# Eighth end tile of every fourth edge step moved to a separate buffer, with half of those tiles fetched row by row from the sync queue

A Trainium2 kernel in raw Bass, reviewed for correctness before it was run.

## The reference

~~~python
import numpy as np
import jax
import jax.numpy as jnp
def _softmax(x, axis=-1):
    return jax.nn.softmax(x, axis=axis)
def _gelu(x):
    return jax.nn.gelu(x, approximate=True)
def _silu(x):
    return jax.nn.silu(x)
def _sigmoid(x):
    return jax.nn.sigmoid(x)
def _layernorm(x, axis=-1, eps=1e-05):
    m = jnp.mean(x, axis=axis, keepdims=True)
    v = jnp.var(x, axis=axis, keepdims=True)
    return (x - m) / jnp.sqrt(v + eps)
def _scatter_add(tgt, idx, src, axis=0):
    return tgt.at[idx].add(src)
def _segment_sum(src, seg, n):
    return jax.ops.segment_sum(src, seg, n)
kernel_name = 'mk_gnn_preln_d1_gnn_r32_8821ce'
def setup_inputs(seed: int=0):
    np.random.seed(seed)
    _w = jnp.asarray
    def _rec_inputs():
        import jax
        import jax.numpy as jnp
        _gk = jax.random.key(seed)
        x = -0.000202 + 1 * jax.random.normal(jax.random.fold_in(_gk, 1), (50000, 128), jnp.float32)
        src = jax.random.randint(jax.random.fold_in(_gk, 2), (25000,), 0, 50000, jnp.int32)
        dst = jnp.minimum((50000 * jax.random.uniform(jax.random.fold_in(_gk, 3), (25000,)) ** 2.0).astype(jnp.int32), 49999)
        _o = jnp.argsort(dst, stable=True)
        src = src[_o]
        dst = dst[_o]
        edge_attr_32 = 0.000196303 + 1.00016 * jax.random.normal(jax.random.fold_in(_gk, 11), (25000, 32), jnp.float32)
        return (x, src, dst, edge_attr_32)
    x, src, dst, edge_attr_32 = _rec_inputs()
    def _L0_gnn_setup():
        import jax, jax.numpy as jnp
        import numpy as np
        N = 50000
        E = 25000
        NODE_DIM = 128
        EDGE_DIM = 32
        HIDDEN = 128
        def _linear_params(key, fan_in, fan_out):
            kw, kb = jax.random.split(key)
            bound = 1.0 / np.sqrt(fan_in)
            W = jax.random.uniform(kw, (fan_in, fan_out), minval=-bound, maxval=bound, dtype=jnp.float32)
            b = jax.random.uniform(kb, (fan_out,), minval=-bound, maxval=bound, dtype=jnp.float32)
            return (W, b)
        key = jax.random.key(seed)
        ks = jax.random.split(key, 7)
        h = jax.random.normal(ks[0], (N, NODE_DIM), dtype=jnp.float32)
        edge_index = jax.random.randint(ks[1], (2, E), 0, N, dtype=jnp.int64)
        edge_attr = jax.random.normal(ks[2], (E, EDGE_DIM), dtype=jnp.float32)
        Wm1, bm1 = _linear_params(ks[3], 2 * NODE_DIM + EDGE_DIM, HIDDEN)
        Wm2, bm2 = _linear_params(ks[4], HIDDEN, HIDDEN)
        Wu1, bu1 = _linear_params(ks[5], NODE_DIM + HIDDEN, HIDDEN)
        Wu2, bu2 = _linear_params(ks[6], HIDDEN, NODE_DIM)
        return {'h': h, 'edge_attr': edge_attr, 'Wm1': Wm1, 'bm1': bm1, 'Wm2': Wm2, 'bm2': bm2, 'Wu1': Wu1, 'bu1': bu1, 'Wu2': Wu2, 'bu2': bu2, 'edge_index': edge_index}
    _L0_gnn_all = _L0_gnn_setup()
    _L0_gnn_in = {k: v for k, v in _L0_gnn_all.items() if k in ('Wm1', 'bm1', 'Wm2', 'bm2', 'Wu1', 'bu1', 'Wu2', 'bu2')}
    del _L0_gnn_all
    return {'x': x, 'src': src, 'dst': dst, 'edge_attr_32': edge_attr_32, 'L0_gnn_Wm1': _L0_gnn_in['Wm1'], 'L0_gnn_bm1': _L0_gnn_in['bm1'], 'L0_gnn_Wm2': _L0_gnn_in['Wm2'], 'L0_gnn_bm2': _L0_gnn_in['bm2'], 'L0_gnn_Wu1': _L0_gnn_in['Wu1'], 'L0_gnn_bu1': _L0_gnn_in['bu1'], 'L0_gnn_Wu2': _L0_gnn_in['Wu2'], 'L0_gnn_bu2': _L0_gnn_in['bu2']}
def reference(x, src, dst, edge_attr_32, L0_gnn_Wm1, L0_gnn_bm1, L0_gnn_Wm2, L0_gnn_bm2, L0_gnn_Wu1, L0_gnn_bu1, L0_gnn_Wu2, L0_gnn_bu2):
    import jax
    import jax.numpy as jnp
    def _L0_gnn_ref(h, edge_attr, Wm1, bm1, Wm2, bm2, Wu1, bu1, Wu2, bu2, edge_index):
        import jax, jax.numpy as jnp
        import numpy as np
        N = 50000
        E = 25000
        NODE_DIM = 128
        EDGE_DIM = 32
        HIDDEN = 128
        def _linear_params(key, fan_in, fan_out):
            kw, kb = jax.random.split(key)
            bound = 1.0 / np.sqrt(fan_in)
            W = jax.random.uniform(kw, (fan_in, fan_out), minval=-bound, maxval=bound, dtype=jnp.float32)
            b = jax.random.uniform(kb, (fan_out,), minval=-bound, maxval=bound, dtype=jnp.float32)
            return (W, b)
        src = edge_index[0]
        dst = edge_index[1]
        msg_input = jnp.concatenate([h[src], h[dst], edge_attr], axis=-1)
        x = jax.nn.relu(msg_input @ Wm1 + bm1)
        messages = jax.nn.relu(x @ Wm2 + bm2)
        agg = jax.ops.segment_sum(messages, dst, num_segments=N)
        update_input = jnp.concatenate([h, agg], axis=-1)
        u = jax.nn.relu(update_input @ Wu1 + bu1)
        h_new = h + (u @ Wu2 + bu2)
        return h_new
    edge_index = jnp.stack([src, dst])
    h = jnp.maximum(_layernorm(x, axis=-1), 0.0)
    x = x + _L0_gnn_ref(h, edge_attr_32, L0_gnn_Wm1, L0_gnn_bm1, L0_gnn_Wm2, L0_gnn_bm2, L0_gnn_Wu1, L0_gnn_bu1, L0_gnn_Wu2, L0_gnn_bu2, edge_index)
    return x
_drawn_inputs = setup_inputs
def setup_inputs(seed=0):
    import zlib
    import numpy as np
    out = dict(_drawn_inputs(seed))
    spreads = {}
    factors = {'edge_attr_32': 8.0,
     'L0_gnn_Wm1': 6.792,
     'L0_gnn_bm1': 25.389,
     'L0_gnn_Wm2': 4.96,
     'L0_gnn_bm2': 33.164,
     'L0_gnn_bu1': 6.228,
     'L0_gnn_bu2': 4.107}
    for name, (base, spread) in spreads.items():
        noise = np.random.default_rng([zlib.crc32(name.encode()), seed]).standard_normal(out[name].shape)
        drawn = base * np.exp(spread * noise) if base else spread * noise
        out[name] = jnp.asarray(drawn.astype(out[name].dtype))
    for name, factor in factors.items():
        out[name] = (out[name] * factor).astype(out[name].dtype)
    return out
~~~

## The kernel before

This version passed the check below.

Parts that the change does not touch are left out, as marked.

~~~python
from contextlib import ExitStack
import numpy as np
import concourse.bass as bass
from concourse import mybir
F32 = mybir.dt.float32
F32R = mybir.dt.float32r
I32 = mybir.dt.int32
ALU = mybir.AluOpType
ACT = mybir.ActivationFunctionType
AX_X = mybir.AxisListType.X
P = 128
N, E, D, DE = 50000, 25000, 128, 32
W = 4 * P
STEPS = -(-E // W)
ET = 4 * STEPS
SPARE = 3
GROUPS = -(-N // W)
LAST = N - W
NEW = (GROUPS - 1) * W
EPS = 1e-5
STAT = 10
TABLE = 18
AHEAD = 3
assert GROUPS == 2 * STEPS and (NEW - LAST) % 4 == 0
def run_steps(eng, total, first, last, unroll, body):
    first, last = -(-first // unroll) * unroll, last // unroll * unroll
    for s in range(first):
        body(s, s % unroll, s // unroll)
    with eng.Fori(first // unroll, last // unroll) as use:
        for slot in range(unroll):
            body(use * unroll + slot, slot, use)
    for s in range(last, total):
        body(s, s % unroll, s // unroll)
def at_least(s, k):
    return not isinstance(s, int) or s >= k
def below(s, k):
    return not isinstance(s, int) or s < k
def build(nc, x, ends, dst_rows, dst_cols, edge_t, wm1, bm1, wm2, bm2, wu1, bu1, wu2, bu2, out):
    with ExitStack() as ctx:
        def sb(name, shape, dt=F32, on=ctx):
            return on.enter_context(nc.sbuf_tensor(name, shape, dt))
        def ps(name, shape, dt=F32):
            return ctx.enter_context(nc.psum_tensor(name, shape, dt))
        def sem(name):
            return ctx.enter_context(nc.semaphore(name))
        hu_d = nc.dram_tensor("hu_scratch", (GROUPS, P, W), F32).ap()
        xh_d = nc.dram_tensor("xh_scratch", (GROUPS, P, W), F32).ap()
        ext_d = nc.dram_tensor("extremes_scratch", (2, ET), F32).ap()
        rng_d = nc.dram_tensor("ranges_scratch", (GROUPS, 2), I32).ap()
        w_src, w_dst, w_msg = sb("w_src", [P, D]), sb("w_dst", [P, D]), sb("w_msg", [P, D])
# ... lines 51 to 57 left out
        place, ones = sb("place", [P, 4]), sb("ones", [P, 1])
        ranges = sb("ranges", [1, GROUPS * 2], I32)
        msgs = sb("msgs", [P, ET + SPARE, D])
        hu_i, xh_i = sb("hu_i", [P, 4, W]), sb("xh_i", [P, 4, W])
        ht = sb("ht", [P, 2, 4, W])
        xh_o = sb("xh_o", [P, 2, 2, W])
        banks = [ps(f"bank{i}", [P, W]) for i in range(8)]
        s_w = sem("weights_loaded")
        s_idx = sem("indices_loaded")
        s_cst = sem("constants_made")
        s_pre = sem("table_steps")
        s_ext = sem("extremes_moved")
        s_rng = sem("ranges_moved")
        s_xn = [sem(f"nodes_loaded{i}") for i in range(4)]
        s_ed = [sem(f"edges_loaded{i}") for i in range(4)]
        s_xg = [sem(f"ends_gathered{i}") for i in range(4)]
        s_last = [sem(f"last_ends_gathered{t}") for t in range(8)]
        s_made = sem("gathers_issued")
        s_stat = sem("stat")
        s_sd = sem("sd_ready")
        s_zv = sem("z_by_vector")
        s_za = sem("z_by_scalar")
        s_xs, s_xh = sem("x_and_h_summed"), sem("xh_ready")
        s_tre, s_trn = sem("ends_transposed"), sem("nodes_transposed")
        s_hte, s_htn = sem("ht_of_ends_ready"), sem("ht_of_nodes_ready")
        s_hus, s_hu = sem("wh_summed"), sem("wh_ready")
        s_m1, s_m2, s_msg = sem("m1_summed"), sem("m2_summed"), sem("msg_summed")
        s_m1t, s_m2t, s_msgs = sem("m1t_ready"), sem("m2t_ready"), sem("msgs_ready")
        s_sto = [sem(f"scratch_stored{i}") for i in range(2)]
        s_ldh = [sem(f"hu_loaded{i}") for i in range(4)]
# ... lines 88 to 100 left out
        def load_hu(sp, g, slot):
            sp.dma_start(hu_i[:, slot, :], hu_d[g]).then_inc(s_ldh[slot], 16)
        def load_xh(sp, g, slot):
            sp.dma_start(xh_i[:, slot, :], xh_d[g]).then_inc(s_ldx[slot], 16)
        class EdgeTiles:
            def __init__(self, eng, name):
                self.eng = eng
                self.regs = [eng.alloc_register(f"{name}_range{i}") for i in range(8)]
                self.count = eng.alloc_register(f"{name}_count")
                self.in_pair = [eng.alloc_register(f"{name}_in_pair{i}") for i in range(2)]
            def begin(self):
                self.eng.reg_mov(self.count, 0)
# ... lines 113 to 119 left out
            def wait_for_slot(self, pair):
                count = self.in_pair[pair]
                self.eng.wait_ge(s_used[pair], self.eng.snap(count, min_val=1, max_val=GROUPS * ET))
                self.eng.reg_add(count, count, 1)
            def visit(self, g, slot, regular, more, before=None):
                eng = self.eng
                if slot == 0 and at_least(g, 1):
# ... lines 127 to 133 left out
                with eng.If(hi > lo + 2):
                    more(lo + 2, 8 + slot, None)
                    with eng.If(hi > lo + 3):
                        with eng.Fori(lo + 3, hi, 4) as k:
                            more(k, 12, 0)
                            more(k + 1, 13, 0)
                            with eng.If(hi > k + 2):
                                more(k + 2, 14, 1)
                                more(k + 3, 15, 1)
                regular(lo + 1, 2 * slot + 1, 1)
        with ExitStack() as one:
            xg = sb("xg", [P, 4, 8, D], on=one)
            xn = sb("xn", [P, 4, 8, D], on=one)
            zn = sb("zn", [P, 2, 8, D], on=one)
            edge = sb("edge", [DE, 4, W], on=one)
            ident = sb("ident", [P, P], on=one)
            ends_all = sb("ends_all", [P, STEPS, 8], I32, on=one)
            dst_i = sb("dst_i", [P, ET + SPARE], I32, on=one)
            minus_i = sb("minus_i", [P, GROUPS], I32, on=one)
            rows_i = sb("rows_i", [ET // 2, 2, P], I32, on=one)
            ext = sb("ext", [ET // 2, 2, 2], on=one)
            base_i = sb("base_i", [GROUPS, 1], I32, on=one)
            first, last = sb("first", [GROUPS, 1], on=one), sb("last", [GROUPS, 1], on=one)
            lo_f, hi_f = sb("lo_f", [GROUPS, 1], on=one), sb("hi_f", [GROUPS, 1], on=one)
            rng_i = sb("rng_i", [GROUPS, 2], I32, on=one)
            bn = sb("bn", [P, 2, 16, 6], on=one)
            pair, diff = sb("pair", [P, 16, 2], on=one), sb("diff", [P, 16], on=one)
            sq, var, sd = (sb(n, [P, 16], on=one) for n in ("sq", "var", "sd"))
            r0, r1, r2 = (sb(n, [P, 16], on=one) for n in ("r0", "r1", "r2"))
            eps = sb("eps", [P, 1], on=one)
            rstd, shift = (sb(n, [P, 2, 16], on=one) for n in ("rstd", "shift"))
            m1t, m2t = sb("m1t", [P, W], on=one), sb("m2t", [P, W], on=one)
            spare = zn[:, 0, :, :].rearrange("p t d -> p (t d)")
            ext_all = spare[:, 0:2 * ET].rearrange("p (a k) -> p a k", a=2)
            up_f, down_f = spare[:, 2 * ET:3 * ET], spare[:, 3 * ET:4 * ET]
            spare = zn[:, 1, :, :].rearrange("p t d -> p (t d)")[0:GROUPS]
            reaches, hit = spare[:, 0:ET], spare[:, ET:2 * ET]
            ahead, behind = spare[:, 2 * ET:3 * ET], spare[:, 3 * ET:4 * ET]
            rows_f = xh_o[0:ET // 2, 0, 0, 0:2 * P].rearrange("q (k e) -> q k e", k=2)
            node_i = xh_o[:, 0, 1, :].bitcast(I32)
            up_i, down_i = xh_o[:, 1, 0, 0:ET].bitcast(I32), xh_o[:, 1, 0, ET:2 * ET].bitcast(I32)
            p_tr, (p_m1, p_m2, p_msg, p_hu) = banks[0:4], banks[4:8]
            def load_nodes(eng, s, slot):
                if below(s, STEPS - 1):
                    eng.dma_start(xn[:, slot].rearrange("p (h j) d -> p h (j d)", h=2),
                                  x[bass.ds(s * 2 * W, 2 * W), :].rearrange("(h p j) d -> p h (j d)", h=2, p=P)
                                  ).then_inc(s_xn[slot], 16)
                else:
                    for h, row in enumerate((s * 2 * W, LAST)):
                        eng.dma_start(xn[:, slot, 4 * h:4 * h + 4],
                                      x[row:row + W, :].rearrange("(p j) d -> p j d", p=P)).then_inc(s_xn[slot], 16)
            def load_edges(eng, s, slot):
                eng.dma_start(edge[:, slot], edge_t[:, bass.ds(s * W, W)]).then_inc(s_ed[slot], 16)
            def store_hu(eng, s, half):
                eng.wait_ge(s_htn, 2 * (s + 1))
                eng.wait_ge(s_hu, 2 * (s + 1))
                eng.dma_start(hu_d[bass.ds(2 * s, 2)].rearrange("g p f -> p g f"), ht[:, half, 2:4]
                              ).then_inc(s_sto[half], 16)
            def store_xh(eng, s, half):
                eng.wait_ge(s_xh, 2 * (s + 1))
                eng.dma_start(xh_d[bass.ds(2 * s, 2)].rearrange("g p f -> p g f"), xh_o[:, half]
                              ).then_inc(s_sto[half], 16)
            def sync_1(sp):
                sp.dma_start(ends_all[:], ends).then_inc(s_idx, 16)
                sp.dma_start(rows_i[:], dst_rows).then_inc(s_ext, 16)
                load_nodes(sp, 0, 0)
                sp.dma_start(dst_i[:], dst_cols).then_inc(s_ext, 16)
                sp.dma_start(b_m1[:], bm1).then_inc(s_w, 16)
                sp.dma_start(b_m2[:], bm2).then_inc(s_w, 16)
                sp.dma_start(b_u1[:], bu1).then_inc(s_w, 16)
                sp.wait_ge(s_pre, 3)
                for a in range(2):
                    sp.dma_start(ext_d[a].rearrange("(q k) -> q k", k=2), ext[:, a, :]).then_inc(s_ext, 16)
                load_nodes(sp, 1, 1)
                load_edges(sp, 0, 0)
                sp.wait_ge(s_ext, 64)
                for a in range(2):
                    sp.dma_start(ext_all[:, a, :], ext_d[a].partition_broadcast(P)).then_inc(s_ext, 16)
                for to, of in ((w_src, wm1[0:D]), (w_dst, wm1[D:2 * D]), (w_edge, wm1[2 * D:2 * D + DE]), (w_msg, wm2),
                               (w_ua, wu1[D:2 * D])):
                    sp.dma_start(to[:], of).then_inc(s_w, 16)
                load_edges(sp, 1, 1)
                load_nodes(sp, 2, 2)
                load_edges(sp, 2, 2)
                load_nodes(sp, 3, 3)
                load_edges(sp, 3, 3)
                for to, of in ((w_uh, wu1[0:D]), (w_out, wu2), (b_out, bu2)):
                    sp.dma_start(to[:], of).then_inc(s_w, 16)
                sp.wait_ge(s_pre, TABLE)
                sp.dma_start(rng_d, rng_i[:]).then_inc(s_rng, 16)
                sp.wait_ge(s_rng, 16)
                sp.dma_start(ranges[:], rng_d.rearrange("(o g) c -> o (g c)", o=1)).then_inc(s_rng, 16)
                for half in range(2):
                    sp.wait_ge(s_sto[half], 32)
                for t in range(8):
                    sp.wait_ge(s_last[t], 16)
                for g in range(4):
                    load_hu(sp, g, g)
                    load_xh(sp, g, g)
                store_hu(sp, STEPS - 1, (STEPS - 1) % 2)
                store_xh(sp, STEPS - 1, (STEPS - 1) % 2)
            def gpsimd_1(pool, tiles):
                pool.iota(base_i[:], [[0, 1]], base=0, channel_multiplier=W).then_inc(s_cst, 1)
                pool.iota(up_i, [[1, ET]], base=1, channel_multiplier=0).then_inc(s_cst, 1)
                pool.iota(down_i, [[-1, ET]], base=ET, channel_multiplier=0).then_inc(s_cst, 1)
                pool.iota(node_i, [[1, 4], [4, P]], base=0, channel_multiplier=0).then_inc(s_cst, 1)
                pool.iota(minus_i[:], [[-W, GROUPS]], base=0, channel_multiplier=0).then_inc(s_cst, 1)
                pool.memset(ident[:], 0.0).then_inc(s_cst, 1)
                pool.memset(msgs[:, ET:, :], 0.0).then_inc(s_cst, 1)
                pool.memset(eps[:], EPS).then_inc(s_cst, 1)
                pool.wait_ge(s_idx, 16)
                for s in range(STEPS):
                    slot, use = s % 4, s // 4
                    if s >= 4:
                        pool.wait_ge(s_tre, 2 * (s - 3))
                    for t in range(8):
                        n = 8 * s + t
                        if n >= AHEAD:
                            pool.wait_ge(s_made, n - AHEAD + 1)
                        pool.indirect_dma_start(
                            xg[:, slot, t, :], None, x,
                            bass.IndirectOffsetOnAxis(ap=ends_all[:, s, t:t + 1], axis=0), engine_sem=s_made
                            ).then_inc(s_xg[slot] if s < STEPS - 1 else s_last[t], 16)
                    if s == 0:
                        pool.wait_ge(s_cst, 6)
                        pool.affine_select(out=ident[:], in_=ident[:], compare_op=ALU.not_equal, fill=1.0, base=0,
                                           pattern=[[-1, P]], channel_multiplier=1).then_inc(s_cst, 1)
            def start_table(dve, did):
                dve.wait_ge(s_ext, 32)
                did(dve.tensor_copy(rows_f, rows_i[:]))
                did(dve.tensor_reduce(ext[:, 0, :], rows_f, AX_X, ALU.min), False)
                did(dve.tensor_reduce(ext[:, 1, :], rows_f, AX_X, ALU.max), False)
                did(dve.tensor_copy(dst_f[:], dst_i[:]), False)
                dve.wait_ge(s_cst, 5)
                did(dve.tensor_copy(node[:], node_i), False)
# ... lines 269 to 271 left out
                did(dve.memset(minus_base[:, GROUPS - 1:GROUPS], -float(LAST)), False)
                did(dve.tensor_scalar(first[:], base_i[:], float(LAST), None, ALU.min), False)
                did(dve.tensor_scalar(last[:], base_i[:], float(LAST), float(W - 1), ALU.min, ALU.add))
            def finish_table(dve, did):
                dve.wait_ge(s_ext, 96)
                did(dve.tensor_scalar(reaches, ext_all[0:GROUPS, 1, :], first[:], None, ALU.is_ge))
                did(dve.scalar_tensor_tensor(out=hit, in0=ext_all[0:GROUPS, 0, :], scalar=last[:],
                                             in1=reaches, op0=ALU.is_le, op1=ALU.mult))
# ... lines 280 to 282 left out
                did(dve.tensor_reduce(lo_f[:], behind, AX_X, ALU.max))
                did(dve.tensor_scalar(r0[0:GROUPS, 0:1], lo_f[:], 2.0, None, ALU.max))
                dve.tensor_scalar(rng_i[:, 0:1], r0[0:GROUPS, 0:1], -1.0, float(ET), ALU.mult, ALU.add)
                did(dve.tensor_scalar(r1[0:GROUPS, 0:1], r0[0:GROUPS, 0:1], -1.0, float(ET + 2), ALU.mult, ALU.add))
                did(dve.tensor_tensor(rng_i[:, 1:2], r1[0:GROUPS, 0:1], hi_f[:], ALU.max))
            def vector_1(dve, tiles):
                steps = [0]
                def did(ins, wait=True):
                    steps[0] += 1
                    ins.then_inc(s_pre, 1)
                    if wait:
                        dve.wait_ge(s_pre, steps[0])
                start_table(dve, did)
                def stat_of_nodes(s, slot, t):
                    return dve.bn_stats(bn[:, slot % 2, 8 + t, :], xn[:, slot, t, :])
                def stat_of_ends(s, slot, use):
                    if below(s, STEPS - 1):
                        dve.wait_ge(s_xg[slot], 128 * use + 128)
                    for t in range(8):
                        if not below(s, STEPS - 1):
                            dve.wait_ge(s_last[t], 16)
                        ins = dve.bn_stats(bn[:, (slot + 1) % 2, t, :], xg[:, slot, t, :])
                    ins.then_inc(s_stat, 1)
                def statistics(s, slot, between):
                    half = slot % 2
                    of = slice(0 if at_least(s, 1) else 8, 16 if below(s, STEPS) else 8)
                    if at_least(s, 2):
                        dve.wait_ge(s_za, 2 * (s - 1))
                        dve.wait_ge(s_zv, 2 * (s - 2))
                    dve.wait_ge(s_stat, STAT * s + 1)
                    dve.tensor_tensor(pair[:, of], bn[:, half, of, 1:3], bn[:, half, of, 4:6], ALU.add).then_inc(s_stat, 1)
                    dve.tensor_tensor(diff[:, of], bn[:, half, of, 1], bn[:, half, of, 4], ALU.subtract
                                      ).then_inc(s_stat, 1)
                    between(0)
                    dve.wait_ge(s_stat, STAT * s + 3)
                    dve.scalar_tensor_tensor(out=sq[:, of], in0=diff[:, of], scalar=0.25, in1=diff[:, of], op0=ALU.mult,
                                             op1=ALU.mult).then_inc(s_stat, 1)
                    between(1)
                    dve.wait_ge(s_stat, STAT * s + 4)
                    dve.scalar_tensor_tensor(out=var[:, of], in0=pair[:, of, 1], scalar=1.0 / D, in1=sq[:, of], op0=ALU.mult,
                                             op1=ALU.add).then_inc(s_stat, 1)
                    for i in range(2, 6):
                        between(i)
                    dve.wait_ge(s_sd, s + 1)
                    dve.reciprocal(r0[:, of], sd[:, of]).then_inc(s_stat, 1)
                    between(6)
                    dve.wait_ge(s_stat, STAT * s + 6)
                    dve.scalar_tensor_tensor(out=r1[:, of], in0=r0[:, of], scalar=-0.5, in1=r0[:, of], op0=ALU.mult,
                                             op1=ALU.mult).then_inc(s_stat, 1)
                    between(7)
                    dve.wait_ge(s_stat, STAT * s + 7)
                    dve.scalar_tensor_tensor(out=r2[:, of], in0=var[:, of], scalar=EPS, in1=r1[:, of], op0=ALU.add,
                                             op1=ALU.mult).then_inc(s_stat, 1)
                    between(8)
                    dve.wait_ge(s_stat, STAT * s + 8)
                    dve.scalar_tensor_tensor(out=rstd[:, half, of], in0=r2[:, of], scalar=1.5, in1=r0[:, of], op0=ALU.add,
                                             op1=ALU.mult).then_inc(s_stat, 1)
                    between(9)
                    dve.wait_ge(s_stat, STAT * s + 9)
                    dve.scalar_tensor_tensor(out=shift[:, half, of], in0=pair[:, of, 0], scalar=-0.5, in1=rstd[:, half, of],
                                             op0=ALU.mult, op1=ALU.mult).then_inc(s_stat, 1)
                    between(10)
                    between(11)
                def x_plus_h(s, slot, h):
                    half = slot % 2
                    dve.tensor_tensor(xh_o[:, half, h, :].rearrange("p (j d) -> p j d", j=4),
                                      zn[:, half, 4 * h:4 * h + 4, :], xn[:, slot, 4 * h:4 * h + 4, :], ALU.add
                                      ).then_inc(s_xs, 1)
                def add_b_out(s, slot, h):
                    dve.wait_ge(s_xs, 2 * s + h + 1)
                    dve.tensor_tensor(xh_o[:, slot % 2, h, :], xh_o[:, slot % 2, h, :], b_out[:], ALU.add
                                      ).then_inc(s_xh, 1)
                def normalise(s, slot):
                    dve.wait_ge(s_stat, STAT * (s + 2))
                    half = (slot + 1) % 2
                    for t in range(8):
                        ins = dve.tensor_scalar(xg[:, slot, t, :], xg[:, slot, t, :], rstd[:, half, t:t + 1],
                                                shift[:, half, t:t + 1], ALU.mult, ALU.add)
                        if t % 4 == 3:
                            ins.then_inc(s_zv, 1)
                def body(s, slot, use):
                    prev, after = (slot - 1) % 4, (slot + 1) % 4
                    if not at_least(s, 1):
                        dve.wait_ge(s_xn[0], 16)
                        for t in range(8):
                            ins = stat_of_nodes(0, 0, t)
                        ins.then_inc(s_stat, 1)
                        finish_table(dve, did)
                        assert steps[0] == TABLE
                    if below(s, STEPS - 1):
                        dve.wait_ge(s_xn[after], 16 * (use + (slot == 3)) + (16 if below(s, STEPS - 2) else 32))
                    def between(i):
                        if i < 8 and below(s, STEPS - 1):
                            stat_of_nodes(s + 1, after, i)
                        if i == 8 and at_least(s, 1):
                            dve.wait_ge(s_za, 2 * s)
                            if at_least(s, 3):
                                dve.wait_ge(s_sto[prev % 2], 64 * use + 32 * ((slot - 1) // 2))
                        if i in (8, 9) and at_least(s, 1):
                            x_plus_h(s - 1, prev, i - 8)
                        if i >= 10 and at_least(s, 1):
                            if not at_least(s, 2):
                                dve.wait_ge(s_w, 16 * 11)
                            add_b_out(s - 1, prev, i - 10)
                    def nothing(i):
                        pass
                    statistics(s, slot, between if below(s, STEPS - 1) else nothing)
                    if at_least(s, 1):
                        normalise(s - 1, prev)
                    if not below(s, STEPS - 1):
                        for i in range(8, 12):
                            between(i)
                    if not at_least(s, 4) and at_least(s, 3):
                        tiles.begin()
                    if below(s, STEPS):
                        stat_of_ends(s, slot, use)
                run_steps(dve, STEPS + 1, 4, STEPS - 2, 4, body)
            def scalar_1(act, tiles):
                act.wait_ge(s_w, 16 * 11)
                act.wait_ge(s_cst, 8)
                def root(s):
                    of = slice(0 if at_least(s, 1) else 8, 16 if below(s, STEPS) else 8)
                    act.wait_ge(s_stat, STAT * s + 5)
                    act.activation(sd[:, of], var[:, of], ACT.Sqrt, bias=eps[:]).then_inc(s_sd, 1)
                def normalise(s, slot, tiles_of):
                    act.wait_ge(s_stat, STAT * s + 10)
                    for t in tiles_of:
                        ins = act.activation(zn[:, slot % 2, t - 8, :], xn[:, slot, t - 8, :], ACT.Relu,
                                             bias=shift[:, slot % 2, t:t + 1], scale=rstd[:, slot % 2, t:t + 1])
                    ins.then_inc(s_za, 1)
                def relu_ends(s, slot):
                    for q in range(2):
# ... lines 415 to 431 left out
                def msgs_of(s):
                    act.wait_ge(s_msg, s + 1)
                    act.activation(msgs[:, bass.ds(4 * s, 4), :], p_msg[:].rearrange("p (j d) -> p j d", j=4),
                                   ACT.Copy).then_inc(s_msgs, 1)
                def body(s, slot, use):
                    prev = (slot - 1) % 4
                    if at_least(s, 2) and below(s, STEPS - 2):
                        act.wait_ge(s_xs, 2 * (s - 1))
                        load_nodes(act, s + 2, (slot + 2) % 4)
# ... lines 441 to 490 left out
            def tensor_1(pe, tiles):
                pe.wait_ge(s_w, 16 * 11)
                pe.wait_ge(s_cst, 9)
                def transposes_of_ends(s, slot):
                    for q in range(2):
                        pe.wait_ge(s_zv, 2 * s + q + 1)
                        if at_least(s, 1):
                            pe.wait_ge(s_hte, 2 * (s - 1) + q + 1)
                        for j in range(4):
                            ins = pe.transpose(p_tr[q][:, j * P:(j + 1) * P], xg[:, slot, 4 * q + j, :], ident[:])
                        ins.then_inc(s_tre, 1)
                def transposes_of_nodes(s, slot):
                    for q in range(2):
# ... lines 504 to 506 left out
                        for j in range(4):
                            ins = pe.transpose(p_tr[2 + q][:, j * P:(j + 1) * P], zn[:, slot % 2, 4 * q + j, :], ident[:])
                        ins.then_inc(s_trn, 1)
                def w_h(s, slot, n):
                    pe.wait_ge(s_htn, 2 * s + 1 + n)
# ... lines 512 to 527 left out
                def msg_of(s):
# ... lines 529 to 531 left out
                    for j in range(4):
                        ins = pe.matmul(p_msg[:, j * D:(j + 1) * D], m2t[:, j * P:(j + 1) * P], w_ua[:],
                                        start=True, stop=True)
                    ins.then_inc(s_msg, 1)
                def body(s, slot, use):
                    prev, prev2 = (slot - 1) % 4, (slot - 2) % 4
                    if at_least(s, 2):
# ... lines 539 to 576 left out
        with ExitStack() as two:
# ... lines 578 to 583 left out
            def sync_2(sp):
                for half in range(2):
                    sp.wait_ge(s_sto[half], 32 * ((STEPS + 1 - half) // 2))
                def store(g, slot):
                    sp.wait_ge(s_fin, g + 1)
                    if below(g, GROUPS - 1):
                        rows, of = out[bass.ds(g * W, W), :], out_o[:, slot, :]
                    else:
                        rows, of = out[NEW:N, :], out_o[(NEW - LAST) // 4:P, slot, :]
                    sp.dma_start(rows.rearrange("(p j) d -> p (j d)", j=4), of).then_inc(s_out[slot], 16)
                def body(g, slot, use):
                    if at_least(g, 3) and below(g, GROUPS - 1):
                        sp.wait_ge(s_ut, g - 2)
# ... lines 597 to 603 left out
                for slot in range(4):
                    sp.wait_ge(s_out[slot], 16 * len(range(slot, GROUPS, 4)))
            def gpsimd_2(pool, tiles):
                pool.wait_ge(s_pre, TABLE)
                tiles.begin()
                def body(g, slot, use):
                    def part(k, at):
                        return pool.tensor_tensor(low[:, at, :], msgs[:, k, :], high[:, at, :].bitcast(F32), ALU.subtract)
                    def regular(k, at, n):
                        pool.wait_ge(s_hi, 2 * g + n + 1)
                        part(k, at).then_inc(s_lo, 1)
                    def more(k, at, pair):
                        pool.wait_ge(s_hi_x, tiles.up_to())
                        part(k, at).then_inc(s_lo_x, 1)
                    def place_of(k):
                        if slot < 3:
                            if at_least(g, 4):
                                pool.wait_ge(s_dist, 3 * use + slot - 2)
                            pool.tensor_tensor(place[:, slot:slot + 1], dst_f[:, bass.ds(k, 1)],
                                               minus_base[:, bass.ds(g, 1)], ALU.add).then_inc(s_rel, 1)
                    if not at_least(g, 1):
                        pool.memset(ones[:], 1.0).then_inc(s_one, 1)
                    tiles.visit(g, slot, regular, more, place_of)
                run_steps(pool, GROUPS, 4, GROUPS, 4, body)
            def vector_2(dve, tiles):
# ... lines 629 to 646 left out
                def add_w_h(g, slot, use):
                    dve.wait_ge(s_agg, g + 1)
                    dve.wait_ge(s_ldh[slot], 16 * use + 16)
                    dve.tensor_tensor(hu_i[:, slot, :], p_agg[slot][:], hu_i[:, slot, :], ALU.add).then_inc(s_pre_u, 1)
                def finish(g, slot, use):
                    dve.wait_ge(s_o, g + 1)
# ... lines 653 to 655 left out
                    elif not at_least(g, 1):
                        for half in range(2):
                            dve.wait_ge(s_sto[half], 32 * ((STEPS + 1 - half) // 2))
                    dve.tensor_tensor(out_o[:, slot, :], p_out[slot][:], xh_i[:, slot, :], ALU.add).then_inc(s_fin, 1)
                def body(g, slot, use):
                    if below(g, GROUPS):
                        onehots(g, slot)
# ... lines 663 to 667 left out
            def scalar_2(act, tiles):
# ... lines 669 to 697 left out
                def u_of(g, slot):
                    act.wait_ge(s_pre_u, g + 1)
                    if at_least(g, 2):
                        act.wait_ge(s_o, g - 1)
                    act.activation(u_t[:, slot % 2, :], hu_i[:, slot, :], ACT.Relu).then_inc(s_ut, 1)
                def body(g, slot, use):
                    if below(g, GROUPS):
                        high_parts(g, slot, use)
# ... lines 706 to 708 left out
            def tensor_2(pe, tiles):
                def sums(g, slot, use):
# ... lines 711 to 715 left out
                    def regular(k, at, n):
# ... lines 717 to 724 left out
                        if n == 1:
                            ins.then_inc(s_agg, 1)
                    def more(k, at, pair):
                        count = tiles.up_to()
# ... lines 729 to 731 left out
                        if pair is not None:
                            ins.then_inc(s_used[pair], 1)
                    if at_least(g, 4):
                        pe.wait_ge(s_pre_u, g - 3)
                    tiles.visit(g, slot, regular, more)
                def outs(g, slot):
# ... lines 738 to 741 left out
                    for j in range(4):
                        ins = pe.matmul(to[:, j * D:(j + 1) * D], u_t[:, slot % 2, j * P:(j + 1) * P],
                                        w_out[:], start=True, stop=True)
                    ins.then_inc(s_o, 1)
                def body(g, slot, use):
                    if at_least(g, 3):
                        outs(g - 3, (slot - 3) % 4)
                    if below(g, GROUPS):
                        sums(g, slot, use)
                run_steps(pe, GROUPS + 3, 8, GROUPS, 4, body)
            def sync(sp):
                sync_1(sp)
                sync_2(sp)
            def gpsimd(pool):
                tiles = EdgeTiles(pool, "pool")
                gpsimd_1(pool, tiles)
                gpsimd_2(pool, tiles)
            def vector(dve):
                tiles = EdgeTiles(dve, "dve")
# ... lines 761 to 766 left out
            def tensor(pe):
                tiles = EdgeTiles(pe, "pe")
                tensor_1(pe, tiles)
                tensor_2(pe, tiles)
            with nc.Block() as block:
                block.sync(sync)
                block.gpsimd(gpsimd)
                block.vector(vector)
                block.scalar(scalar)
                block.tensor(tensor)
def kernel(**inputs):
    import concourse.bacc as bacc
    from concourse.bass_utils import run_bass_kernel_spmd
    src, dst = np.asarray(inputs["src"]), np.asarray(inputs["dst"])
    pad = ET * P - E
    both = np.stack([np.pad(a, (0, pad)).reshape(STEPS, 4, P) for a in (src, dst)], 1)
    ends = both.reshape(STEPS, 8, P).transpose(2, 0, 1)
    dst_rows = np.pad(dst, (0, pad), mode="edge").reshape(ET // 2, 2, P)
    dst_cols = np.pad(dst, (0, pad + SPARE * P), constant_values=-1).reshape(ET + SPARE, P).T
    edge_t = np.pad(np.asarray(inputs["edge_attr_32"]), ((0, pad), (0, 0))).T
    def get(name):
        return np.asarray(inputs["L0_gnn_" + name])
    arrays = {
        "x": np.asarray(inputs["x"]), "ends": ends, "dst_rows": dst_rows, "dst_cols": dst_cols, "edge_t": edge_t,
        "wm1": get("Wm1"), "bm1": get("bm1").reshape(D, 1), "wm2": get("Wm2"), "bm2": get("bm2").reshape(D, 1),
        "wu1": get("Wu1"), "bu1": get("bu1").reshape(D, 1), "wu2": get("Wu2"),
        "bu2": np.broadcast_to(get("bu2"), (P, 4, D)).reshape(P, W),
    }
    arrays = {k + "_in": np.ascontiguousarray(v) for k, v in arrays.items()}
    nc = bacc.Bacc("TRN2", target_bir_lowering=False, num_devices=1)
    args = [nc.dram_tensor(k, v.shape, mybir.dt.from_np(v.dtype), kind="ExternalInput").ap() for k, v in arrays.items()]
    out = nc.dram_tensor("out", (N, D), F32, kind="ExternalOutput").ap()
    build(nc, *args, out)
    return run_bass_kernel_spmd(nc, [arrays], core_ids=[0]).results[0]["out"]
~~~

## The change

The change takes load off the Pool queue, which issues every indirect gather of node rows. The eighth tile of each slot-3 step now lands in `far`, a view of the still idle `xh_i`. For six of those steps (`BY_ROW`) the sync engine fetches the 128 rows itself, reading indices into registers and issuing one plain DMA per row well ahead of use. The vector loop is unrolled by eight so that the two kinds of slot-3 step can be told apart, and `normalise` writes its result to the usual place in `xg`.

~~~diff
--- before.py
+++ after.py
@@ -20,8 +20,9 @@
 EPS = 1e-5
 STAT = 10
 TABLE = 18
 AHEAD = 3
+BY_ROW = range(7, STEPS - 1, 8)
 assert GROUPS == 2 * STEPS and (NEW - LAST) % 4 == 0
 def run_steps(eng, total, first, last, unroll, body):
     first, last = -(-first // unroll) * unroll, last // unroll * unroll
     for s in range(first):
@@ -34,9 +35,9 @@
 def at_least(s, k):
     return not isinstance(s, int) or s >= k
 def below(s, k):
     return not isinstance(s, int) or s < k
-def build(nc, x, ends, dst_rows, dst_cols, edge_t, wm1, bm1, wm2, bm2, wu1, bu1, wu2, bu2, out):
+def build(nc, x, ends, row_ends, dst_rows, dst_cols, edge_t, wm1, bm1, wm2, bm2, wu1, bu1, wu2, bu2, out):
     with ExitStack() as ctx:
         def sb(name, shape, dt=F32, on=ctx):
             return on.enter_context(nc.sbuf_tensor(name, shape, dt))
         def ps(name, shape, dt=F32):
@@ -71,8 +72,9 @@
         s_xn = [sem(f"nodes_loaded{i}") for i in range(4)]
         s_ed = [sem(f"edges_loaded{i}") for i in range(4)]
         s_xg = [sem(f"ends_gathered{i}") for i in range(4)]
         s_last = [sem(f"last_ends_gathered{t}") for t in range(8)]
+        s_far, s_row = sem("far_tiles_gathered"), sem("rows_fetched")
         s_made = sem("gathers_issued")
         s_stat = sem("stat")
         s_sd = sem("sd_ready")
         s_zv = sem("z_by_vector")
@@ -172,8 +174,10 @@
             rows_f = xh_o[0:ET // 2, 0, 0, 0:2 * P].rearrange("q (k e) -> q k e", k=2)
             node_i = xh_o[:, 0, 1, :].bitcast(I32)
             up_i, down_i = xh_o[:, 1, 0, 0:ET].bitcast(I32), xh_o[:, 1, 0, ET:2 * ET].bitcast(I32)
             p_tr, (p_m1, p_m2, p_msg, p_hu) = banks[0:4], banks[4:8]
+            far = xh_i[:, 1:4, :].rearrange("p a (b d) -> p (a b) d", d=D)
+            row_i = hu_i[0:1, 0:2, :].rearrange("o a w -> o (a w)")[:, 0:P * len(BY_ROW)].bitcast(I32)
             def load_nodes(eng, s, slot):
                 if below(s, STEPS - 1):
                     eng.dma_start(xn[:, slot].rearrange("p (h j) d -> p h (j d)", h=2),
                                   x[bass.ds(s * 2 * W, 2 * W), :].rearrange("(h p j) d -> p h (j d)", h=2, p=P)
@@ -194,8 +198,9 @@
                 eng.dma_start(xh_d[bass.ds(2 * s, 2)].rearrange("g p f -> p g f"), xh_o[:, half]
                               ).then_inc(s_sto[half], 16)
             def sync_1(sp):
                 sp.dma_start(ends_all[:], ends).then_inc(s_idx, 16)
+                sp.dma_start(row_i, row_ends).then_inc(s_idx, 16)
                 sp.dma_start(rows_i[:], dst_rows).then_inc(s_ext, 16)
                 load_nodes(sp, 0, 0)
                 sp.dma_start(dst_i[:], dst_cols).then_inc(s_ext, 16)
                 sp.dma_start(b_m1[:], bm1).then_inc(s_w, 16)
@@ -222,14 +227,24 @@
                 sp.wait_ge(s_pre, TABLE)
                 sp.dma_start(rng_d, rng_i[:]).then_inc(s_rng, 16)
                 sp.wait_ge(s_rng, 16)
                 sp.dma_start(ranges[:], rng_d.rearrange("(o g) c -> o (g c)", o=1)).then_inc(s_rng, 16)
+                sp.wait_ge(s_idx, 32)
+                row_regs = [sp.alloc_register(f"row{i}") for i in range(16)]
+                with sp.Fori(0, len(BY_ROW)) as n:
+                    for p in range(0, P, 16):
+                        sp.load(row_regs, row_i[0:1, bass.ds(n * P + p, 16)])
+                        for i, reg in enumerate(row_regs):
+                            sp.dma_start(far[p + i:p + i + 1, bass.ds(2 * n + 1, 1), :].rearrange("o k d -> o (k d)"),
+                                         x[bass.ds(sp.snap(reg, min_val=0, max_val=N - 1), 1), :]).then_inc(s_row, 16)
                 for half in range(2):
                     sp.wait_ge(s_sto[half], 32)
                 for t in range(8):
                     sp.wait_ge(s_last[t], 16)
                 for g in range(4):
                     load_hu(sp, g, g)
+                    if g == 0:
+                        sp.wait_ge(s_zv, 2 * (STEPS - 1))
                     load_xh(sp, g, g)
                 store_hu(sp, STEPS - 1, (STEPS - 1) % 2)
                 store_xh(sp, STEPS - 1, (STEPS - 1) % 2)
             def gpsimd_1(pool, tiles):
@@ -240,21 +255,26 @@
                 pool.iota(minus_i[:], [[-W, GROUPS]], base=0, channel_multiplier=0).then_inc(s_cst, 1)
                 pool.memset(ident[:], 0.0).then_inc(s_cst, 1)
                 pool.memset(msgs[:, ET:, :], 0.0).then_inc(s_cst, 1)
                 pool.memset(eps[:], EPS).then_inc(s_cst, 1)
-                pool.wait_ge(s_idx, 16)
+                pool.wait_ge(s_idx, 32)
+                n = 0
                 for s in range(STEPS):
                     slot, use = s % 4, s // 4
                     if s >= 4:
                         pool.wait_ge(s_tre, 2 * (s - 3))
                     for t in range(8):
-                        n = 8 * s + t
+                        if t == 7 and s in BY_ROW:
+                            continue
+                        to, landed = xg[:, slot, t, :], s_xg[slot] if s < STEPS - 1 else s_last[t]
+                        if t == 7 and slot == 3:
+                            to, landed = far[:, use, :], s_far
                         if n >= AHEAD:
                             pool.wait_ge(s_made, n - AHEAD + 1)
                         pool.indirect_dma_start(
-                            xg[:, slot, t, :], None, x,
-                            bass.IndirectOffsetOnAxis(ap=ends_all[:, s, t:t + 1], axis=0), engine_sem=s_made
-                            ).then_inc(s_xg[slot] if s < STEPS - 1 else s_last[t], 16)
+                            to, None, x, bass.IndirectOffsetOnAxis(ap=ends_all[:, s, t:t + 1], axis=0),
+                            engine_sem=s_made).then_inc(landed, 16)
+                        n += 1
                     if s == 0:
                         pool.wait_ge(s_cst, 6)
                         pool.affine_select(out=ident[:], in_=ident[:], compare_op=ALU.not_equal, fill=1.0, base=0,
                                            pattern=[[-1, P]], channel_multiplier=1).then_inc(s_cst, 1)
@@ -294,15 +314,22 @@
                         dve.wait_ge(s_pre, steps[0])
                 start_table(dve, did)
                 def stat_of_nodes(s, slot, t):
                     return dve.bn_stats(bn[:, slot % 2, 8 + t, :], xn[:, slot, t, :])
-                def stat_of_ends(s, slot, use):
+                def stat_of_ends(s, slot, use, eighth, turn):
                     if below(s, STEPS - 1):
-                        dve.wait_ge(s_xg[slot], 128 * use + 128)
+                        dve.wait_ge(s_xg[slot], (112 if slot == 3 else 128) * (use + 1))
                     for t in range(8):
+                        of = xg[:, slot, t, :]
                         if not below(s, STEPS - 1):
                             dve.wait_ge(s_last[t], 16)
-                        ins = dve.bn_stats(bn[:, (slot + 1) % 2, t, :], xg[:, slot, t, :])
+                        elif slot == 3 and t == 7:
+                            if eighth == 3:
+                                dve.wait_ge(s_far, 16 * turn + 16)
+                            else:
+                                dve.wait_ge(s_row, (16 * P) * turn + 16 * P)
+                            of = far[:, use, :]
+                        ins = dve.bn_stats(bn[:, (slot + 1) % 2, t, :], of)
                     ins.then_inc(s_stat, 1)
                 def statistics(s, slot, between):
                     half = slot % 2
                     of = slice(0 if at_least(s, 1) else 8, 16 if below(s, STEPS) else 8)
@@ -351,17 +378,19 @@
                 def add_b_out(s, slot, h):
                     dve.wait_ge(s_xs, 2 * s + h + 1)
                     dve.tensor_tensor(xh_o[:, slot % 2, h, :], xh_o[:, slot % 2, h, :], b_out[:], ALU.add
                                       ).then_inc(s_xh, 1)
-                def normalise(s, slot):
+                def normalise(s, slot, use):
                     dve.wait_ge(s_stat, STAT * (s + 2))
                     half = (slot + 1) % 2
                     for t in range(8):
-                        ins = dve.tensor_scalar(xg[:, slot, t, :], xg[:, slot, t, :], rstd[:, half, t:t + 1],
+                        of = far[:, use, :] if slot == 3 and t == 7 else xg[:, slot, t, :]
+                        ins = dve.tensor_scalar(xg[:, slot, t, :], of, rstd[:, half, t:t + 1],
                                                 shift[:, half, t:t + 1], ALU.mult, ALU.add)
                         if t % 4 == 3:
                             ins.then_inc(s_zv, 1)
-                def body(s, slot, use):
+                def body(s, eighth, turn):
+                    slot, use = eighth % 4, 2 * turn + eighth // 4
                     prev, after = (slot - 1) % 4, (slot + 1) % 4
                     if not at_least(s, 1):
                         dve.wait_ge(s_xn[0], 16)
                         for t in range(8):
@@ -387,17 +416,17 @@
                     def nothing(i):
                         pass
                     statistics(s, slot, between if below(s, STEPS - 1) else nothing)
                     if at_least(s, 1):
-                        normalise(s - 1, prev)
+                        normalise(s - 1, prev, use - (slot == 0))
                     if not below(s, STEPS - 1):
                         for i in range(8, 12):
                             between(i)
                     if not at_least(s, 4) and at_least(s, 3):
                         tiles.begin()
                     if below(s, STEPS):
-                        stat_of_ends(s, slot, use)
-                run_steps(dve, STEPS + 1, 4, STEPS - 2, 4, body)
+                        stat_of_ends(s, slot, use, eighth, turn)
+                run_steps(dve, STEPS + 1, 8, STEPS - 2, 8, body)
             def scalar_1(act, tiles):
                 act.wait_ge(s_w, 16 * 11)
                 act.wait_ge(s_cst, 8)
                 def root(s):
@@ -780,15 +809,16 @@
     src, dst = np.asarray(inputs["src"]), np.asarray(inputs["dst"])
     pad = ET * P - E
     both = np.stack([np.pad(a, (0, pad)).reshape(STEPS, 4, P) for a in (src, dst)], 1)
     ends = both.reshape(STEPS, 8, P).transpose(2, 0, 1)
+    row_ends = ends[:, list(BY_ROW), 7].T.reshape(1, -1)
     dst_rows = np.pad(dst, (0, pad), mode="edge").reshape(ET // 2, 2, P)
     dst_cols = np.pad(dst, (0, pad + SPARE * P), constant_values=-1).reshape(ET + SPARE, P).T
     edge_t = np.pad(np.asarray(inputs["edge_attr_32"]), ((0, pad), (0, 0))).T
     def get(name):
         return np.asarray(inputs["L0_gnn_" + name])
     arrays = {
-        "x": np.asarray(inputs["x"]), "ends": ends, "dst_rows": dst_rows, "dst_cols": dst_cols, "edge_t": edge_t,
+        "x": np.asarray(inputs["x"]), "ends": ends, "row_ends": row_ends, "dst_rows": dst_rows, "dst_cols": dst_cols, "edge_t": edge_t,
         "wm1": get("Wm1"), "bm1": get("bm1").reshape(D, 1), "wm2": get("Wm2"), "bm2": get("bm2").reshape(D, 1),
         "wu1": get("Wu1"), "bu1": get("bu1").reshape(D, 1), "wu2": get("Wu2"),
         "bu2": np.broadcast_to(get("bu2"), (P, 4, D)).reshape(P, W),
     }
~~~

## The check

The check is the build for the chip, then a run in the instruction-level simulator with its race detector on. The run must end, and the outputs must be finite and agree with the reference within bounds. The ways it can end:

A. it passes
B. a data race: two accesses to the same memory (SBUF, PSUM or DRAM) that nothing orders, a PSUM bank conflict among them
C. a semaphore race: a wait that different increments can meet, or an increment or clear that is not ordered with a wait and can change what the wait sees
D. deadlock or hang: instructions wait on each other for ever, whether the build finds the cycle, the simulator stops, or the run times out
E. NaN or inf turns up in an output or on the way
F. wrong values: finite, but they differ from the reference by more than the check allows
G. a read of memory that was never written or still holds another tile's data, or an access out of bounds
H. the build refuses the kernel: no space, an operand or instruction that the hardware rules do not allow, or a check of the builder such as low-precision accumulation
I. the chip stops the program with an error

## The review, before the run

**Constants.** STEPS is 49, ET is 196 and GROUPS is 98. `BY_ROW = range(7, 48, 8)` gives steps 7, 15, 23, 31, 39 and 47, so there are six trips.

**Layout of `far`.** `xh_i[:, 1:4, :]` gives 12 tiles of 128 columns. Slot-3 steps are s = 4·use+3 with use 0..11, so the tiles suffice. Row steps have use 1, 3, ..., 11, which matches `2 * n + 1`. Each tile is written once.

**Row indices.** `ends[:, list(BY_ROW), 7].T.reshape(1, -1)` is ordered n·128+p, matching `n * P + p`. `row_i` takes 768 of the 1024 words in `hu_i[0:1, 0:2]`. The order of `arrays` matches the new signature of `build`.

**`s_idx`.** There are two DMAs, and both waits shown ask for 32, the total. Safe.

**`s_xg`.** Slot 3 now gets seven gathers per use and the wait is `112 * (use + 1)`. Other slots keep 128. Step 48 uses `s_last`. Gathers for a slot's next use are held by `pool.wait_ge(s_tre, 2 * (s - 3))`, so no later increment is in flight. Safe.

**`s_far`.** Gathers at s = 3, 11, ..., 43 are awaited at 16·turn+16, the last at 96. The gather for s = 11 waits for the transposes of step 7. Those follow vector's `s_far` wait for step 3, so only one increment is outstanding. Safe.

**`s_made`.** `n` now counts issued gathers only, so the skipped tiles do not shift the wait. Safe.

**Write of `xg[:, 3, 7]` by `normalise`.** It must follow the PE transposes of step s-4. The `s_xg[3]` wait covers gathers issued after that `s_tre` value, so the order holds transitively.

**Reuse of `xh_i` and `hu_i`.** `sp.wait_ge(s_zv, 2 * (STEPS - 1))` is 96, reached after step 47 is normalised. That is the last read of `far`, and it precedes the loads into `xh_i`. `load_hu` follows the register loads from `row_i` in sync program order. No cycle appears, because vector reaches 96 without these loads.

**Vector unroll.** The first eight steps are peeled, the loop covers turns 1..4 (s = 8..39), and s = 40..49 are peeled. `use = 2 * turn + eighth // 4` equals the old s//4. `use - (slot == 0)` is right for the previous step.

**`s_row` (least trusted).** The sync loop issues 128 DMAs per trip, each with `.then_inc(s_row, 16)`, for six trips: 768 DMAs and a total of 12288. The loop contains no wait, so trip 1 is issued directly behind trip 0 and rows of both are in flight together.

Vector then executes `dve.wait_ge(s_row, (16 * P) * turn + 16 * P)`, that is 2048 at step 7, 4096 at step 15, and so on. The value 2048 can mean "any 128 rows", not only "the 128 rows of trip 0". If 127 rows of trip 0 and one of trip 1 have landed, the wait passes while one partition of `far[:, 1, :]` is still unwritten.

The Trainium skill, page "DMA: Bandwidth & Descriptors", says completion is not FIFO per issuing engine. It also says two in-flight DMAs on one semaphore can satisfy a threshold meant for the first. A shared sync queue therefore does not close this.

Only the wait at 12288 is sound, because it needs every increment. The five thresholds before it can each be met by different sets of increments.

The rest of the kernel avoids this pattern. `s_last` has one semaphore per tile, `s_ldh` and `s_xn` have one per slot, and `s_ext` stages are separated by waits. Here one semaphore per trip would be needed, or a wait that holds a trip back until vector has consumed the previous threshold.

A detector that took one queue's completions as ordered would let this pass. A detector working only on memory would report the `far` read against the row DMA instead. Sixteen row registers on sync and the wide `sp.load` are a small build risk. Numerics are unchanged.

A 18, B 9, C 61, D 2, E 1, F 2, G 2, H 4, I 1.

Forecast: C.

## The result

The version failed with a semaphore race.

~~~text
SemaphoreRace: SP (I-116) increments semaphore 127:rows_fetched from 2048 to 2064 and is not ordered after DVE (I-5200)'s wait for it >= 2048, which can be met by SP (I-116) (incremented it to 16), SP (I-129) (incremented it to 32), SP (I-142) (incremented it to 48), SP (I-155) (incremented it to 64), SP (I-168) (incremented it to 80), SP (I-181) (incremented it to 96), SP (I-194) (incremented it to 112), SP (I-207) (incremented it to 128), SP (I-220) (incremented it to 144), SP (I-233) (incremented it to 160), SP (I-246) (incremented it to 176), SP (I-259) (incremented it to 192), SP (I-272) (incremented it to 208), SP (I-285) (incremented it to 224), SP (I-298) (incremented it to 240), SP (I-311) (incremented it to 256), SP (I-331) (incremented it to 272), SP (I-344) (incremented it to 288), SP (I-357) (incremented it to 304), SP (I-370) (incremented it to 320), SP (I-383) (incremented it to 336), SP (I-396) (incremented it to 352), SP (I-409) (incremented it to 368), SP (I-422) (incremented it to 384), SP (I-435) (incremented it to 400), SP (I-448) (incremented it to 416), SP (I-461) (incremented it to 432), SP (I-474) (incremented it to 448), SP (I-487) (incremented it to 464), SP (I-500) (incremented it to 480), SP (I-513) (incremented it to 496), SP (I-526) (incremented it  [cut]
~~~

## The repair

A later version passed the same check. Against the failing version:

~~~diff
--- before.py
+++ after.py
@@ -230,18 +230,19 @@
                 sp.dma_start(ranges[:], rng_d.rearrange("(o g) c -> o (g c)", o=1)).then_inc(s_rng, 16)
                 sp.wait_ge(s_idx, 32)
                 row_regs = [sp.alloc_register(f"row{i}") for i in range(16)]
                 with sp.Fori(0, len(BY_ROW)) as n:
                     for p in range(0, P, 16):
                         sp.load(row_regs, row_i[0:1, bass.ds(n * P + p, 16)])
                         for i, reg in enumerate(row_regs):
                             sp.dma_start(far[p + i:p + i + 1, bass.ds(2 * n + 1, 1), :].rearrange("o k d -> o (k d)"),
                                          x[bass.ds(sp.snap(reg, min_val=0, max_val=N - 1), 1), :]).then_inc(s_row, 16)
+                    sp.wait_ge(s_row, n * (16 * P) + 16 * P)
                 for half in range(2):
                     sp.wait_ge(s_sto[half], 32)
                 for t in range(8):
                     sp.wait_ge(s_last[t], 16)
                 for g in range(4):
                     load_hu(sp, g, g)
                     if g == 0:
                         sp.wait_ge(s_zv, 2 * (STEPS - 1))
                     load_xh(sp, g, g)
~~~

## Why

**The lines at fault.** In `sync_1` the loop `with sp.Fori(0, len(BY_ROW)) as n:` runs six trips. Each trip issues 128 row DMAs, each ending in `.then_inc(s_row, 16)`. No wait stands between one trip and the next.

On the vector side, `stat_of_ends` takes one trip's worth at a time with `dve.wait_ge(s_row, (16 * P) * turn + 16 * P)`. That gives 2048 at step 7, 4096 at step 15 and so on up to 12288 at step 47.

**The arithmetic of the message.** One trip adds 128 × 16 = 2048. The message lists I-116 as the instruction that took the semaphore to 16, so it is the first row DMA of the loop body. The increment "from 2048 to 2064" is number 129. With 128 DMAs per trip, that is the same instruction in the second trip, n = 1.

The listed numbers rise by 13 per DMA. They jump by 20 from I-311 to I-331, after sixteen DMAs, where the next `sp.load` stands.

I-5200 on DVE is the wait for 2048. The sync queue goes from the last row of n = 0 to the first row of n = 1 with no wait on `s_row`, so the DMAs of both trips can be in flight together. The count of 2048 can then be made of 127 rows of n = 0 and one row of n = 1. DVE would pass its wait and read `far[:, 1, :]` with one row still missing.

The part of the message that is shown names the first such increment. By the same count the thresholds 4096 to 10240 have the same weakness. Only 12288 needs every increment. No run shows those later thresholds reported on their own.

**The repair.** It adds one line at the end of each trip: `sp.wait_ge(s_row, n * (16 * P) + 16 * P)`. Sync now issues no DMA of trip n + 1 until the semaphore has reached 2048·(n + 1). Up to that moment only trips 0 to n have been issued, and their increments total exactly that value. The value therefore means that every row of those trips has landed.

When DVE passes the same threshold, the count can have been met in one way only. It does not matter that sync may run ahead of DVE afterwards: each trip writes its own tile of `far`, and the semaphore only rises. This is a cure and not a silencing, because the data that DVE reads is now guaranteed to be there.

The new wait cannot close a cycle, since it waits only for DMAs already issued by the same queue. Its price is that trips no longer overlap; no timing of it is shown.

**Lines that have nothing to do with it.** The 112 count on `s_xg[3]`, the `s_far` waits, the renumbered `n` for `s_made`, the unroll by eight, the layout of `far` and `row_i`, and the `s_zv` wait before `load_xh` are all unchanged in the version that passed.

**What is not settled.** The tool text is cut. It shows that the ordering is missing, not that stale rows were read in this run. Whether the outputs of the failing version would have been wrong is not run.

## On a chip

It could do harm on a chip: the Trainium skill, page "DMA: Bandwidth & Descriptors", says that completion is not in issue order and reports stale partitions on trn2 when two in-flight DMAs shared one semaphore. DVE could then read rows of `far` that have not landed and produce wrong messages for those edges. Whether it happens depends on how late DVE reaches the wait and on the order in which the rows land, and no chip run of this kernel is shown.

## The review in hindsight

The review named the fault and the letter. The deciding step was "The loop contains no wait, so trip 1 is issued directly behind trip 0 and rows of both are in flight together", followed by reading 2048 as "any 128 rows". Its example lets one row of trip 1 count towards 2048, and the increment the tool reports, 2048 to 2064 in issue order, is the first row DMA of trip 1. It also refused to take the shared sync queue as an ordering.

One real flaw lies in the remedy. The review says "one semaphore per trip would be needed, or a wait that holds a trip back until vector has consumed the previous threshold". The passing version has neither. The repair makes sync wait only for its own trip's DMAs, with no signal from vector, and the check passes. The question is whether later increments can help meet a threshold, and here a wait by the issuing engine for that same value, placed before the next trip, rules that out.

The areas it closed as safe, among them `s_xg`, `s_far`, `s_made` and the reuse of `xh_i`, stand unchanged in the passing version.

## What to carry to other kernels

When a loop issues batches of DMAs on one semaphore and a consumer waits for a batch's cumulative count, check whether any DMA of the next batch can be in flight before that count is reached. If it can, the count says how many increments have arrived, not which DMAs have landed, and a shared issuing queue does not help. Check whether the issuing engine waits for the batch's full count before it starts the next batch, as it does in the passing version. If batches reuse a buffer, which they do not here, check also that the next batch waits for the reader.
